# A change to a kernel

A Trainium2 kernel in Tile. Each change is traced through the code before it is run; then its result is given, and at the end why.

## The inputs

From the reference program:

~~~python
kernel_name = 'mk_decoder_preln_d1_seqx_r4_f050b2'
~~~

The reference program's inputs, by name, type and shape:

~~~text
x: float32 [2, 512, 1024]
ctx_4096: float32 [2, 1024, 1024]
L0_attn_w_in: float32 [2568, 1024]
L0_attn_conv_w: float32 [1536, 4]
L0_attn_conv_b: float32 [1536]
L0_attn_A_log: float32 [8]
L0_attn_D: float32 [8]
L0_attn_dt_bias: float32 [8]
L0_attn_w_out: float32 [1024, 1024]
L0_attn_ln1_w: float32 [1024]
L0_attn_ln2_w: float32 [1024]
L0_attn_gate_w: float32 [3584, 1024]
L0_attn_up_w: float32 [3584, 1024]
L0_attn_down_w: float32 [1024, 3584]
L0_xattn_x1_scale: float32 [1]
L0_xattn_x1_zp: float32 [1]
L0_xattn_x2_scale: float32 [1]
L0_xattn_x2_zp: float32 [1]
L0_ffn_w1: float32 [3584, 1024]
L0_ffn_mean_w1: float32 [3584, 1024]
L0_ffn_w2: float32 [1024, 3584]
L0_ffn_mean_w2: float32 [1024, 3584]
L0_ffn_w3: float32 [3584, 1024]
L0_ffn_mean_w3: float32 [3584, 1024]
~~~

## The kernel

This version passes the check below. Parts that the changes do not touch are left out, as marked.

~~~python
from contextlib import ExitStack, nullcontext
import numpy as np
import concourse.bass as bass
import concourse.bacc as bacc
import concourse.tile as tile
from concourse import mybir
from concourse.bass_utils import run_bass_kernel_spmd
from concourse.masks import make_identity
F32 = mybir.dt.float32
BF16 = mybir.dt.bfloat16
AF = mybir.ActivationFunctionType
ALU = mybir.AluOpType
# ... lines 13 to 16 left out
L = 512
D = 1024
KC = D // P
NT = NB * L // P
TPB = L // P
# ... lines 22 to 33 left out
def decoder(ctx, tc, a, out):
    nc = tc.nc
    const = ctx.enter_context(tc.tile_pool(name="const", bufs=1))
    xpool = ctx.enter_context(tc.tile_pool(name="xres", bufs=1))
# ... lines 38 to 98 left out
    def to_feature_major(name, pool, src, dst, t, w=None, tag="tr", split=True):
        c = (t % TPB) * P
        for half in range(2):
# ... lines 102 to 108 left out
            elif half == 0 or not split:
                wb = w[:, half * 4 : half * 4 + 4].unsqueeze(2).to_broadcast([P, 4, P])
# ... lines 111 to 129 left out
        nc.vector.tensor_scalar(de2, off["x2"], float(D), None, ALU.mult)
# ... lines 131 to 152 left out
    def add(out_, x, y):
        return nc.vector.tensor_tensor(out_, x, y, ALU.add)
# ... lines 155 to 177 left out
    psum = ctx.enter_context(tiles_waited(name="bank", bufs=1, space=PSUM))
    def bank(k, name, shape=(P, 512)):
        return psum.tile(list(shape), F32, tag=f"k{k}", name=name)
    class BlockProduct:
        def __init__(self, places, pl, name, A, B, copied=lambda ins: None):
            self.places, self.pl, self.name, self.A, self.B = places, pl, name, A, B
            self.banks = {}
            self.copied = copied
        def mm(self, x, i, onto=False):
            if x not in self.banks:
                self.banks[x] = bank(self.places["abcd".index(x)], f"{self.name}{x}")
            for k in range(4):
                nc.tensor.matmul(
                    self.banks[x], self.A[i][:, k, :], self.B[i][:, k, :],
                    start=not onto and k == 0, stop=k == 3, skip_group_check=onto,
                )
        def t(self, x):
            return self.pl["p1" if x in ("p1", "c11") else "tmp"].tile([P, L], F32, tag="tmp", name=f"{self.name}{x}")
        def begin(self):
            self.mm("a", 1)
            self.p1 = self.t("p1")
            self.copied(nc.scalar.copy(self.p1, self.banks["a"]).ins)
        def c11(self):
            self.mm("a", 2, True)
        def others(self, then=lambda: None):
            ps = self.banks
            u2, u3, c22 = (self.t(x) for x in ("u2", "u3", "c22"))
            self.mm("b", 6)
            add(u2, self.p1, ps["b"])
            self.mm("c", 5)
            self.mm("d", 4)
            self.mm("b", 7, True)
            add(u3, self.p1, ps["b"])
# ... lines 211 to 213 left out
            self.mm("c", 3, True)
            self.last = nc.vector.tensor_tensor(u2, u2, ps["c"], ALU.add).ins
# ... lines 216 to 219 left out
    def down_blocks(b, t, fix=lambda fn: fn()):
        b12, b11, b21, b22 = (b[:, i, :] for i in range(4))
        t1, t2, t3, t4 = (t[:, i, :] for i in range(4))
        fix(lambda: sub(t3, b22, b12))
        fix(lambda: sub(t1, b12, b11))
        fix(lambda: sub(t2, b22, t1))
        fix(lambda: sub(t4, b21, t2))
    def hidden_blocks(h):
        a11, a12, a22, a21, s2, s3, s4 = (h[:, i, :] for i in range(7))
        on_dve(lambda: sub(s3, a11, a21))
        on_dve(lambda: add(a21, a21, a22))
        on_dve(lambda: sub(s2, a21, a11))
        on_dve(lambda: sub(s4, a12, s2))
    def gate_up(pl, i, after=None):
# ... lines 234 to 238 left out
    def ordered(last_, fn):
        with tc.issue_after(last_[0]) if last_ and last_[0] else nullcontext():
            ins = fn().ins
        if last_:
            last_[:] = [ins]
        return ins
    def on_act(fn):
        return ordered(act_last, fn)
    def on_dve(fn):
        return ordered(dve_last, fn)
    def on_pe(fn):
        with tc.issue_after(pe_last[0]) if pe_last and pe_last[0] else nullcontext():
            fn()
        if pe_last:
            pe_last[:] = [last_on(mybir.EngineType.PE)]
    def last_on(engine):
        return next(ins for ins in reversed(traced) if ins.engine == engine)
    def in_turn(*parts):
        for part in parts:
            with tc.issue_after(last["pe"]) if "pe" in last else nullcontext():
                part()
            last["pe"] = last_on(mybir.EngineType.PE)
    POOLS = dict(t8=1, w=2, w1=2, raw=2, ap=1, hp=1, o1=1, o12=2, o67=1, px=2, s23=1, s4=2, y12=1, y67=1, y54=1, ex=1, b4=2, t4=1)
    def open_pools(g, name, names, counts={}, **kw):
        return {x: g.enter_context(tiles_waited(name=f"{name}{x}", bufs=counts.get(x, POOLS[x]), **kw)) for x in names}
    def first_two(name, act, pl, i, gw, uw, banks):
        O = pl["o12" if "o12" in pl else "o1"].tile([P, 2, 2, L], F32, tag="o", name=f"{name}o12_{i}")
        ps = []
        def step(p, x, w):
            if not p:
                ps.append(bank(banks[x], f"{name}a{x}_{i}"))
# ... lines 270 to 275 left out
            on_pe(product)
            on_act(lambda: nc.scalar.copy(O[:, p, x, :], ps[x]))
        return O, [lambda p=p, x=x, w=w: step(p, x, w) for p in range(2) for x, w in enumerate((gw, uw))]
# ... lines 279 to 283 left out
    class SecondDiffs:
# ... lines 285 to 296 left out
        def step(self, at):
# ... lines 298 to 315 left out
            if n < self.count:
                w = self.raw[n % 2]
                sub_ = nc.gpsimd.tensor_tensor(w, w, self.base[n % 2], ALU.subtract).ins
# ... lines 319 to 327 left out
    with ExitStack() as m:
# ... lines 329 to 338 left out
        pl = {
            "p1": proj.enter_context(tiles_waited(name="wp1", bufs=2)),
# ... lines 341 to 343 left out
        class trans:
            places = (6, 7)
            @classmethod
            def tile(cls, shape, _, tag, name):
                turn[0] += 1
                return bank(cls.places[turn[0] % len(cls.places)], name, shape)
# ... lines 350 to 352 left out
        dps = bank(3, "dps", (P, NT, HEADS))
        def first_stats(t):
            st = small.tile([P, 2, 6], F32, tag="bn_s", name=f"ln1_{t}_st")
            for i in range(2):
                on_dve(lambda: nc.vector.bn_stats(st[:, i, :], xr[t][:, i * 512 : (i + 1) * 512]))
            return st
        def first_scale(t, st):
            mv = mv1[:, t, :]
            e = small.tile([P, 2], F32, tag="e2", name=f"e2_{t}")
            on_dve(lambda: nc.vector.bn_aggr(mv, st.rearrange("p a b -> p (a b)")))
            on_dve(lambda: nc.vector.tensor_scalar(e[:, 0:1], mv[:, 1:2], EPS, None, ALU.add))
            on_dve(lambda: nc.vector.scalar_tensor_tensor(e[:, 1:2], e[:, 0:1], EPS, mv[:, 1:2], ALU.mult, ALU.add))
            nc.gpsimd.tensor_tensor(r1[:, t, :], e, mhalf, ALU.pow)
        def first_rows(t):
            nb = small.tile([P, 1], F32, tag="nb", name=f"nb1_{t}")
            r = r1[:, t, 1:2]
            on_dve(lambda: nc.vector.scalar_tensor_tensor(nb, mv1[:, t, 0:1], -1.0, r, ALU.mult, ALU.mult))
# ... lines 370 to 372 left out
        def first_turned(t):
            c, h1 = (t % TPB) * P, h1s.pop(t)
            for half in range(2):
# ... lines 376 to 380 left out
                if half == 0:
                    on_dve(lambda: nc.vector.tensor_tensor(d, ps, ln1[:, :4].unsqueeze(2).to_broadcast([P, 4, P]), ALU.mult))
# ... lines 383 to 402 left out
        blocks = [
            BlockProduct(
                (top, 1, 2, 3), pl, f"p0{i}", {1: w[:, :4, :P], 2: w[:, 4:, :P]}, halves,
                lambda ins: diffs2.step(ins) if diffs2 else None,
            )
            for i, (top, w) in enumerate(zip((0, 4, 5), ws))
# ... lines 409 to 424 left out
        def second(t):
            in_turn(beside.pop(0), lambda: first_turned(t), lambda: dt_product(t))
        norms(TPB, TPB, second)
        normed = dve_last[0]
        for x in (act_last, dve_last):
            x.clear()
        nc.vector.scalar_tensor_tensor(nb1, mv1[:, :, 0], -1.0, r1[:, :, 0], ALU.mult, ALU.mult)
        with tc.issue_after(normed):
            blocks[0].A = weight_blocks(sp, "p00", ws[0])
# ... lines 434 to 437 left out
        with tc.issue_after(normed):
            for i in (1, 2):
                blocks[i].A = weight_blocks(sp, f"p0{i}", ws[i])
            quant_terms()
        raw2 = xpool.tile([P, 2, D], F32, tag="x6", name="raw2")
# ... lines 443 to 449 left out
        def time_steps():
            nc.vector.tensor_tensor(dv, dps, dtb.unsqueeze(1).to_broadcast([P, NT, HEADS]), ALU.add)
# ... lines 452 to 465 left out
            nc.vector.tensor_tensor(da, dt, aneg.unsqueeze(1).to_broadcast([P, NT, HEADS]), ALU.mult)
            aps = bank(6, "aps", (P, 4, P))
# ... lines 468 to 470 left out
            cps = bank(7, "cps", (P, 4, P))
# ... lines 472 to 475 left out
        def room(o, n, nm):
            if n not in o:
                pool, shape = {"x": (xb, [P, L]), "B": (xb, [P, L]), "C": (cp, [P, HPG, L]), "z": (zp, [P, HPG, L])}[n]
                o[n] = pool.tile(shape, F32, tag=n, name=f"m{n}{nm}")
            return o[n]
        def projected(g, i, block):
            block.B = B1
            four = block.others() if block.banks else block.whole()
            while to_turn:
                to_turn.pop(0)()
            if i < 3:
                c11 = block.t("c11")
                diffs2.step(nc.scalar.copy(c11, four[0]).ins)
                four = (c11,) + four[1:]
            for j, b, src in ((0, 0, four[0]), (1, 1, four[3]), (1, 0, four[2]), (0, 1, four[1])):
                o, nm = got[g][b], f"{g}{b}"
                if i >= 3:
                    at = nc.scalar.activation(room(o, "z", nm)[:, 2 * (i - 3) + j, :], src, AF.Silu)
                    if (j, b) == (0, 0):
                        diffs2.step(at.ins)
# ... lines 496 to 505 left out
                if i == 0:
                    key = ("xt", "Bt")[j]
                    o[key] = xb.tile([P, TPB, P], F32, tag=key, name=f"m{key}{nm}")
                    def turned(src=dst, dst=o[key], nm=f"tp{g}_{j}_{b}"):
                        tp = bank(4, nm, (P, TPB, P))
# ... lines 511 to 514 left out
        def project(g, *tiles):
            for i in tiles:
                w = load_win(g, i)
                A = weight_blocks(sp, f"p{g}{i}", w)
                projected(g, i, BlockProduct((0, 1, 2, 3), pl, f"p{g}{i}", A, B1, diffs2.step))
        def scan_chunk(g, b, c, o, state):
# ... lines 521 to 524 left out
            csb = bank(4, f"csb{nm}", (P, HPG, P))
# ... lines 526 to 539 left out
            cb = bank(6, f"cb{nm}", (P, HPG, P))
            nc.tensor.matmul(cb, o["B"][:, cols], o["C"][:, :, cols], start=True, stop=True)
# ... lines 542 to 546 left out
            y = bank(5, f"y{nm}", (P, HPG, P))
# ... lines 548 to 551 left out
            if c < TPB - 1:
# ... lines 553 to 557 left out
                st = bank(7, f"st{nm}", (P, HPG, P))
# ... lines 559 to 598 left out
        keep, more = kw[:, :4, :], kw[:, 4:, :]
        (b11, b12), (b21, b22) = wo
        a11, a12, a21, a22 = (got[g][b]["z"] for b, g in ((0, 0), (0, 1), (1, 0), (1, 1)))
        A = {1: a11, 2: a12, 3: s2, 4: a22, 5: a11, 6: s2, 7: a21}
        B = {1: b11, 2: b21, 3: b22, 4: t2, 5: b11, 6: t2, 7: b12}
# ... lines 604 to 610 left out
        def tokens(fn, out_, x, y):
            for c in range(TPB):
                cs_ = slice(c * P, c * P + P)
                fn(out_[:, :, cs_], x[:, :, cs_], y[:, :, cs_])
        count = [0]
        def out_tile(p, t, use):
            ps = bank(count[0] % 4, f"op{p}_{t}")
            count[0] += 1
            for k in range(4):
                nc.tensor.matmul(
                    ps, A[p][:, k, t * P : t * P + P], B[p][:, k, :], start=(k == 0), stop=(k == 3)
                )
            use(t, ps)
        def out_product(p, use):
            for t in range(TPB):
                out_tile(p, t, use)
        def into(t, i, j, v):
            d = xr[TPB * i + t][:, 512 * j : 512 * j + 512]
            add(d, d, v)
        h2s = {}
        def finish(t):
            if t % TPB == 0:
                h2T.append(actp.tile([P, KC, L], F32, tag="act", name=f"h2T{t // TPB}"))
            h2 = h2s[t] = rows.tile([P, D], F32, tag="ra", name=f"h2_{t}")
            rr = rms_scale(f"rms2_{t}", xr[t], h2)
            nc.scalar.activation(h2, xr[t], AF.Identity, scale=rr)
        def turned(t):
            to_feature_major("h2T", trans, h2s.pop(t), h2T[t // TPB], t, ln2, split=False)
        def use1(t, ps):
            nc.scalar.copy(keep[:, t, :], ps)
            into(t, 0, 0, ps)
        def use6(t, ps):
            add(keep[:, t, :], keep[:, t, :], ps)
            add(more[:, t, :], more[:, t, :], ps)
            into(t, 0, 1, keep[:, t, :])
            into(t, 1, 0, more[:, t, :])
            into(t, 1, 1, more[:, t, :])
        def use5(t, ps):
            into(t, 0, 1, ps)
            into(t, 1, 1, ps)
        def use3(t, ps):
            into(t, 0, 1, ps)
            finish(t)
        def use4(t, ps):
            into(t, 1, 0, ps)
            finish(TPB + t)
        sub(b12, b22, b12)
        add(t2, b12, b11)
        tokens(sub, a21, a11, a21)
        out_product(1, use1)
        out_product(7, lambda t, ps: add(more[:, t, :], keep[:, t, :], ps))
        sub(b11, b22, t2)
        tokens(sub, s2, a22, a21)
        tokens(add, a11, s2, a11)
        out_product(2, lambda t, ps: into(t, 0, 0, ps))
        out_product(6, use6)
        sub(t2, b21, t2)
        tokens(sub, s2, a12, s2)
        out_product(5, use5)
        gm = ExitStack()
        mpl = open_pools(gm, "m", ("w", "w1", "s23", "s4", "o1"), side="right")
        mlp_weights = [gate_up(mpl, i) for i in (0, 1)]
        begun_m, first_m = first_two("m", h2T, mpl, 0, *mlp_weights[0], (4, 5))
        parts = [lambda t=t: out_tile(3, t, use3) for t in range(TPB)]
        parts += [lambda t=t: out_tile(4, t, use4) for t in range(TPB)]
        parts += first_m
        for n, part in enumerate(parts):
            in_turn(part)
            if 2 <= n < 2 + NT:
                in_turn(lambda: turned(n - 2))
    H, Q = NG // 2, 256
    def second_level_right(b, t2, t3, t4, fix=lambda fn: fn()):
        b11, b12, b21, b22 = (b[:, :, k : k + 2, c : c + Q] for k in (0, 2) for c in (0, Q))
        fix(lambda: sub(t3, b22, b12))
        fix(lambda: sub(b12, b12, b11))
        fix(lambda: sub(t2, b22, b12))
        fix(lambda: sub(t4, b21, t2))
        return {1: b11, 2: b21, 3: b22, 4: t4, 5: b12, 6: t2, 7: t3}
    def second_level_left(g_, u_, s1, s2, s3, s4, fix=lambda fn: fn()):
        a11, a12, a21, a22 = g_[:, :, :2], g_[:, :, 2:], u_[:, :, :2], u_[:, :, 2:]
        fix(lambda: sub(s3, a11, a21))
        fix(lambda: add(s1, a21, a22))
# ... lines 693 to 699 stand in the diff
                for k in range(2):
                    nc.tensor.matmul(
                        ps[x][:, q, :], A[i][:, q, k, :], B[i][q][:, k, :] if isinstance(B[i], tuple) else B[i][:, q, k, :],
                        start=not onto and q == 0 and k == 0, stop=k == 1, skip_group_check=onto or q > 0,
                    )
        c11, u2, u3, c22 = (O[:, :, x, c : c + Q] for x in (0, 1) for c in (0, Q))
        on_pe(lambda: mm("a", 1))
        on_act(lambda: nc.scalar.copy(p1, ps["a"]))
        copied()
        on_pe(lambda: mm("b", 6))
        on_dve(lambda: add(u2, p1, ps["b"]))
        summed()
        on_pe(lambda: mm("c", 5))
# ... lines 713 to 725 stand in the diff
    def gates(name, act, acts, g, pl, weights, down_weight, begun, ex, side, third=()):
        fix = on_dve if third else lambda fn: fn()
        act_last[:] = [None]
        dve_last[:] = [None]
        pe_last[:] = [None]
        late = []
        dram = [
            [tc.dram_tile([P, 7, 512], F32, name=f"{name}{x}d{i}") for i in range(NG)] for x in ("h", "w")
        ]
        with g:
            t23 = pl["ap"].tile([P, 2, 4, L], F32, tag="t23", name=f"{name}t23")
            t4 = pl["ap"].tile([P, 4, L], F32, tag="t4", name=f"{name}t4")
# ... lines 738 to 744 stand in the diff
                y = pl["y12"].tile([P, 3 - len(more), 2, 2, P], F32, tag="y", name=f"{name}y12_{i}")
                return second_level_left(gv, uv, uv[:, :, :2], *(y[:, j] for j in range(3 - len(more))), *more, fix=fix)
            def third_left(i, gw, uw):
# ... lines 748 to 758 stand in the diff
                    a11, a12, a21, a22 = (w[:, k : k + 4, c : c + P] for c in (0, P) for k in (0, 4))
                    two = pl["s23"].tile([P, 2, 4, P], F32, tag=x, name=f"{name}{x}{i}s")
                    four = pl["s4"].tile([P, 4, P], F32, tag=x, bufs=1 if third or x == "g" else 2, name=f"{name}{x}{i}s4")
                    fix(lambda: sub(two[:, 1], a11, a21))
                    fix(lambda: add(a21, a21, a22))
                    fix(lambda: sub(two[:, 0], a21, a11))
                    fourths.append(lambda four=four, a12=a12, two=two: sub(four, a12, two[:, 0]))
                    if not i or x == "u":
                        fix(fourths.pop())
                    s23.append(two)
                    A.append({3: four, 4: a22, 5: a21})
                y = pl["y67"].tile([P, 3, 2, 2, P], F32, tag="y", name=f"{name}y67_{i}")
                return A, second_level_left(s23[0], s23[1], s23[1][:, :, :2], *(y[:, j] for j in range(3)), fix=fix)
            fourths = []
            def take_fourths():
                while fourths:
                    on_dve(fourths.pop(0))
            coming = [weights(0, None), weights(1, None)]
            w2, stored = [down_weight(0, None)], None
            A, A67 = left(0, *coming[0])
            for i in range(NG):
                last = i == NG - 1
# ... lines 781 to 791 stand in the diff
                                nc.tensor.matmul(
                                    into[x][j], A[j][p][:, k, :], B[p][:, k, :],
                                    start=not onto and k == 0, stop=k == 3, skip_group_check=onto,
                                )
                        on_pe(column)
# ... lines 797 to 805 stand in the diff
                        if n == 2 and late:
                            for part in late:
                                part()
                            take_fourths()
                        step()
                else:
                    O12 = pl["o12" if "o12" in pl else "o1"].tile([P, 2, 2, L], F32, tag="o", name=f"{name}o12_{i}")
                    p1 = pl["px"].tile([P, 2, Q], F32, tag="p", name=f"{name}p12_{i}")
                    first, second, end = late
                    def summed():
                        second()
# ... lines 817 to 823 stand in the diff
                    c, d = (one("c", 3), one("d", 5)) if third else (one("c", 5), one("d", 4))
# ... lines 825 to 860 stand in the diff
                    onto(C22, C21, c)
                    if i:
                        d = one("d", 4)
                    blocks21 = onto(C21, C21, d)
                    one("c", 3, True)
                coming.pop(0)
                if not last:
                    with tc.issue_after(turn):
                        A, A67 = left(i + 1, *coming[0])
                        if i > 0:
                            A12 = outer_left(i + 1, *coming[0])
                if i == 1:
                    b = act[0].rearrange("p (q k) l -> p q k l", q=2)
                    B12 = second_level_right(b, *ex[3:])
                def down_sums(i=i, last=last):
                    b, sums_to, store = w2.pop(0)
                    with tc.issue_after(begin if last else turn):
                        down_blocks(b, sums_to(), fix)
                    store(dram[1][i])
                def next_weights(i=i, last=last):
                    if not last:
                        w2.append(down_weight(i + 1, stored))
# ... lines 883 to 892 stand in the diff
                if not third and not last:
                    w2.append(down_weight(i + 1, stored))
                def product(slot, o, turn=turn, h=h):
                    on_act(lambda: nc.scalar.activation(o[:, 0], o[:, 0], AF.Silu))
                    with tc.issue_after(turn):
                        nc.vector.tensor_tensor(h[:, slot, :], o[:, 0], o[:, 1], ALU.mult)
                def finished(c=c, O67=O67):
                    onto(O67[:, 0], O67[:, 0], c, on_dve)
                    on_act(lambda: nc.scalar.activation(O67[:, 0, 0], O67[:, 0, 0], AF.Silu))
                def last_product(O67=O67, h=h, last=last):
                    if not last:
# ... lines 904 to 911 stand in the diff
                    for o, _ in parts:
                        on_act(lambda: nc.scalar.activation(o[:, 0], o[:, 0], AF.Silu))
                    next_weights()
                def last_products(parts=parts, h=h):
                    for o, slot in parts:
                        on_dve(lambda: nc.vector.tensor_tensor(h[:, slot, :], o[:, 0], o[:, 1], ALU.mult))
                def put(i=i, h=h, last=last):
                    nonlocal stored
                    if last:
                        nc.sync.dma_start(dram[0][i][:, :3, :], h[:, :3, :])
                    hidden_blocks(h)
                    if last:
                        nc.sync.dma_start(dram[0][i][:, 3:, :], h[:, 3:, :])
                    else:
                        stored = nc.sync.dma_start(dram[0][i], h).ins
                if third:
                    late.extend([finished_third, last_products, put])
                else:
                    for slot, o in ((0, O12[:, 1]), (2, C22), (1, C21)):
                        product(slot, o)
                    if not last:
                        with tc.issue_after(blocks21):
                            side(lambda fn: fn())
                    late.extend([finished, last_product, put])
                if last:
                    for part in late:
                        part()
        for x in (dve_last, act_last, pe_last):
            x.clear()
        acts.close()
        return dram
    def down(name, dram, space, places, finish, work):
        with ExitStack() as g:
            ex = g.enter_context(tiles_waited(name=f"{name}ex", bufs=1))
            tmp = g.enter_context(tiles_waited(name=f"{name}ot", bufs=4))
            if space:
                g.enter_context(tiles_waited(name=f"{name}sk", bufs=1)).tile([P, space], F32, name=f"{name}sk")
            op = [g.enter_context(tiles_waited(name=f"{name}op{j}", bufs=1)) for j in range(12)]
            keep = ex.tile([P, 4, 2, Q], F32, tag="keep", name=f"{name}keep")
            for n, p in enumerate((1, 6, 2, 5, 3, 7, 4)):
                raw = {}
                for j, x in enumerate(("a11", "b11", "b22", "a22", "a21", "b12", "a12", "b21")):
                    dr, slot = (dram[0], A_SLOT[p]) if x[0] == "a" else (dram[1], B_SLOT[p])
                    k, col = (int(x[2]) - 1, int(x[1]) - 1) if x[0] == "a" else (int(x[1]) - 1, int(x[2]) - 1)
                    raw[x] = (op[places[(8 * n + j) % 12]].tile([P, H, Q], F32, tag="o", name=f"{name}{p}{x}"), dr[k * H : k * H + H], slot, col)
                order = raw if n else ("a11", "b11", "a21", "b12", "b22", "b21", "a22", "a12")
                for x in order:
                    tl, dr, slot, col = raw[x]
                    for c in range(H):
                        nc.sync.dma_start(tl[:, c, :], dr[c][:, slot, col * Q : col * Q + Q])
                a11, b11, b22, a22, a21, b12, a12, b21 = (v[0] for v in raw.values())
                s2, t2 = (ex.tile([P, H, Q], F32, tag=f"{x}e", name=f"{name}{x}{p}e") for x in "hw")
                A = {1: a11, 2: a12, 3: s2, 4: a22, 5: a11, 6: s2, 7: a21}
                B = {1: b11, 2: b21, 3: b22, 4: t2, 5: b11, 6: t2, 7: b12}
                ps = {x: bank(k, f"{name}o{p}{x}", (P, 2, Q)) for x, k in zip("abcde", (0, 2, 1, 6, 4))}
                def mm(x, i, onto=False):
                    for m in range(2):
                        for c in range(H):
                            nc.tensor.matmul(
                                ps[x][:, m, :], A[i][:, c, m * P : (m + 1) * P], B[i][:, c, :],
                                start=not onto and m == 0 and c == 0, stop=c == H - 1,
                                skip_group_check=onto or m > 0,
                            )
                def t(x):
                    return tmp.tile([P, 2, Q], F32, tag="t", name=f"{name}{p}{x}")
                def use(th, dh, v):
                    def into(i, j, v):
                        d = pairs[2 * i + th][:, :, 512 * j + Q * dh : 512 * j + Q * dh + Q]
                        add(d, d, v)
                    u = keep[:, 2 * th + dh, :, :]
                    if p == 1:
                        nc.scalar.copy(u, v)
                        into(0, 0, v)
                    elif p in (6, 7):
                        add(u, u, v)
                        for ij in ((0, 1),) if p == 6 else ((1, 0), (1, 1)):
                            into(*ij, u)
                    else:
                        for ij in {2: ((0, 0),), 5: ((0, 1), (1, 1)), 3: ((0, 1),), 4: ((1, 0),)}[p]:
                            into(*ij, v)
# ... lines 992 to 994 left out
                p1, u2, v, c12 = (t(x) for x in ("p1", "u2", "v", "c12"))
# ... lines 996 to 1000 left out
                mm("a", 1)
                nc.scalar.copy(p1, ps["a"])
                sub(b11, b22, t2)
                if n:
                    add(a11, s2, a11)
                    mm("b", 6)
                else:
                    mm("e", 7)
                    sub(s2, a22, a21)
                    add(a11, s2, a11)
                    mm("a", 2, True)
                    mm("b", 6)
                add(u2, p1, ps["b"])
# ... lines 1014 to 1016 left out
                mm("c", 5)
                add(v, u2, ps["c"])
                if n:
                    mm("a", 2, True)
# ... lines 1021 to 1023 left out
                mm("c", 3, True)
# ... lines 1025 to 1028 left out
                if n:
                    mm("e", 7)
# ... lines 1031 to 1035 left out
                mm("d", 4)
# ... lines 1037 to 1040 left out
    class Room:
        def __init__(self, *aps):
            self.aps = list(aps)
        def tile(self, shape, dtype, tag, name):
            self.aps.append(self.aps.pop(0))
            return self.aps[-1]
    def spilled(name, after=None):
# ... lines 1048 to 1070 left out
    more = pl["ex"].tile([P, 3, D], F32, tag="ex", name="mex")
# ... lines 1072 to 1080 left out
    class Diffs:
# ... lines 1082 to 1094 left out
        def step(self, dve):
# ... lines 1096 to 1098 left out
            w, b = self.raw.pop(self.n)
# ... lines 1100 to 1107 left out
    dram = gates(
        "m", h2T, acts, g, pl, lambda i, after: mlp_weights[i] if i < 2 else gate_up(pl, i, after), mlp_down,
        {0: begun_m}, ex[:3] + tuple(more[:, k, :] for k in range(3)), diffs.step,
# ... lines 1111 to 1115 left out
    class psx:
        @staticmethod
        def tile(shape, _, tag, name):
            turn[0] += 1
            return bank((3, 5, 7)[turn[0] % 3], name, shape)
# ... lines 1121 to 1127 left out
    def find_coeff():
        nc.vector.tensor_reduce(tot, sums, AX.X, ALU.add)
# ... lines 1130 to 1134 left out
    class Context:
# ... lines 1136 to 1174 left out
            nc.vector.tensor_tensor(rs, rs, s12e["x2"], ALU.mult)
# ... lines 1176 to 1190 left out
        def normed(self, t):
# ... lines 1192 to 1199 left out
            self.last = nc.scalar.activation(n, xr[t], AF.Identity, bias=nm, scale=r).ins
# ... lines 1201 to 1221 left out
    def work():
# ... lines 1223 to 1229 left out
        for _ in range(2):
            if pending:
                pending.pop(0)()
    down("m", dram, 512, (0, 1, 2, 6, 3, 4, 7, 5, 8, 9, 10, 11), ready, work)
    loads = [ins for ins in traced if ins.engine == mybir.EngineType.SP][-1]
# ... lines 1235 to 1237 left out
    def ffn_weight(i, j, after=None):
        n, base = FFN[j]
        if n == "w2":
            to = pl["b4"].tile([P, 4, 512], F32, tag="b4", name=f"fw2{i}")
# ... lines 1242 to 1257 left out
    early = [[ffn_weight(i, j) for j in (0, 1)] for i in (0, 1)]
    ctx1 = contexts[1]
    begun0, first0 = first_two("f", x3T, pl, 0, *early[0], (0, 1))
    begun1, first1 = first_two("f", x3T, pl, 1, *early[1], (2, 4))
# ... lines 1262 to 1268 left out
    pl.update(open_pools(g, "f", ("hp", "b4", "t4", "y54", "ex"), dict(b4=1)))
# ... lines 1270 to 1272 left out
    more = pl["ex"].tile([P, 3, D], F32, tag="ex", name="fex")
    third = [more[:, k].rearrange("p (q b c) -> p q b c", q=2, b=2) for k in range(3)]
    def ffn_weights(i, after):
        return early[i] if i < 2 else [ffn_weight(i, j, after) for j in (0, 1)]
# ... lines 1277 to 1290 left out
    dram = gates("f", x3T, acts, g, pl, ffn_weights, ffn_down, {0: begun0, 1: begun1}, ex, lambda dve: None, third)
    reloaded("f", xd)
    down("f", dram, 0, (9, 4, 5, 6, 2, 3, 11, 10, 7, 8, 0, 1), store, lambda: None)
def kernel(**inputs):
    f = {k.removeprefix("L0_attn_").removeprefix("L0_xattn_").removeprefix("L0_ffn_"): np.asarray(v) for k, v in inputs.items()}
# ... lines 1296 to 1329 left out
    for n, v in laid.items():
# ... lines 1331 to 1339 left out
~~~

## The check

Each version is built for the chip and then run in the instruction-level simulator with its race detector on. The run must end, and the outputs must be finite and agree with the reference within bounds. A version can fail by a data race, a semaphore race, a deadlock, NaN or inf, wrong values, a read of memory that it has not written, or a refusal by the build. The simulator fills memory that was never written with NaN and refuses most reads of bytes that still belong to an earlier tile. Tile gives a tile its slot at its first write; tiles of one tag take their slots in the order in which the code first writes them, while other ready work may be reordered; a deadlock over slots is found when the kernel is built.

## Change 1, to the kernel above

~~~diff
--- before.py
+++ after.py
@@ -693,7 +693,7 @@
         fix(lambda: sub(s2, s1, a11))
         fix(lambda: sub(s4, a12, s2))
         return {1: a11, 2: a12, 3: s4, 4: a22, 5: s1, 6: s2, 7: s3}
-    def second_level(name, banks, p1, A, B, O, copied=lambda: None, summed=lambda: None, early=False):
+    def second_level(name, banks, p1, A, B, O, copied=lambda: None, summed=lambda: None, early=False, between=lambda: None):
         ps = {x: bank(k, f"{name}{x}", (P, 2, Q)) for x, k in zip("abcd", banks)}
         def mm(x, i, onto=False):
             for q in range(2):
@@ -713,13 +713,17 @@
         if early:
             on_pe(lambda: mm("a", 2, True))
             on_act(lambda: nc.scalar.copy(c11, ps["a"]))
-        on_pe(lambda: mm("d", 4))
-        on_pe(lambda: mm("b", 7, True))
+            on_pe(lambda: mm("b", 7, True))
+            on_pe(lambda: mm("d", 4))
+        else:
+            on_pe(lambda: mm("d", 4))
+            on_pe(lambda: mm("b", 7, True))
         on_dve(lambda: add(u3, p1, ps["b"]))
         on_dve(lambda: add(c22, u3, ps["c"]))
         if not early:
             on_pe(lambda: mm("a", 2, True))
             on_act(lambda: nc.scalar.copy(c11, ps["a"]))
+        between()
         on_dve(lambda: add(u3, u3, ps["d"]))
         on_pe(lambda: mm("c", 3, True))
         on_dve(lambda: add(u2, u2, ps["c"]))
@@ -738,7 +742,8 @@
             B = act_blocks(name, act, (t23[:, 0], t23[:, 1], t4))
             ex = [x.rearrange("p (b c d) -> p b c d", b=2, c=2) for x in ex]
             B67 = second_level_right(t23, *ex[:3])
-            B12 = B54 = A54 = None
+            B12 = A54 = None
+            B54 = {}
             def outer_left(i, gw, uw):
                 gv, uv = (w[:, :, :P].rearrange("p (q k) c -> p q k c", q=2) for w in (gw, uw))
                 more = pl.get("y12_", ())
@@ -748,11 +753,10 @@
                 gv, uv = (w[:, :, P:].rearrange("p (q k) c -> p q k c", q=2) for w in (gw, uw))
                 y = pl["y54"].tile([P, 3, 2, 2, P], F32, tag="y", name=f"{name}y54_{i}")
                 return second_level_left(gv, uv, uv[:, :, :2], *(y[:, j] for j in range(3)), fix=on_dve)
-            def third_right():
-                b5, b4 = (
-                    second_level_right(b.unsqueeze(1), *(x[:, q : q + 1] for x in third), fix=on_dve) for q, b in enumerate((B[5], B[4]))
-                )
-                return {j: (b5[j][:, 0], b4[j][:, 0]) for j in b5}
+            def third_right(q):
+                b = second_level_right(B[(5, 4)[q]].unsqueeze(1), *(x[:, q : q + 1] for x in third), fix=on_dve)
+                for j, x in b.items():
+                    B54[j] = B54.get(j, ()) + (x[:, 0],)
             def left(i, gw, uw):
                 s23, A = [], []
                 for x, w in (("g", gw), ("u", uw)):
@@ -781,11 +785,11 @@
                 X, Y = ((0, 1, 2, 3), (4, 5, 6, 7))[:: 1 if i % 2 else -1]
                 more = third and i > 1
                 if more:
-                    X, Y, Z = ([(4 + 14 * (i - 2) + o + j) % 8 for j in range(6)] for o in (0, 4, 8))
+                    X, Y, Z = ([(14 * (i - 2) + o + j) % 8 for j in range(6)] for o in (0, 4, 8))
                     X, Y = X[:4], Y[:4]
                 def one(x, p, onto=False, into={}):
                     if not onto:
-                        into[x] = [bank((Z if more else X)["ccdd".index(x) + j], f"{name}{i}{x}{p}{j}") for j in range(2)]
+                        into[x] = [bank(((Z if more else X) + Y)["ccddee".index(x) + j], f"{name}{i}{x}{p}{j}") for j in range(2)]
                     for j in range(2):
                         def column():
                             for k in range(4):
@@ -797,9 +801,8 @@
                     return into[x]
                 if i in begun:
                     O12 = begun[i]
-                    for part in late:
-                        part()
-                    take_fourths()
+                    if late:
+                        late.pop(0)()
                 elif i < 2:
                     O12, steps = first_two(name, act, pl, i, *coming[0], X)
                     for n, step in enumerate(steps):
@@ -817,7 +820,9 @@
                         take_fourths()
                     second_level(f"{name}m{i}", X, p1, A12, B12, O12, first, summed)
                     end()
-                if late:
+                    if third and i == 2:
+                        third_right(1)
+                if late and i not in begun:
                     begin = last_on(mybir.EngineType.DVE)
                     late.clear()
                 if i == 0:
@@ -825,36 +830,35 @@
                 p1 = pl["px"].tile([P, 2, Q], F32, tag="p", name=f"{name}p67_{i}")
                 O67 = pl["o67"].tile([P, 2, 2, L], F32, tag="o", name=f"{name}o67_{i}")
                 def summed67(i=i, O12=O12):
-                    nonlocal A54, B54
+                    nonlocal A54
+                    for part in late:
+                        part()
+                    late.clear()
+                    take_fourths()
                     side(on_dve)
                     if i > 1:
                         on_dve(lambda: add(O12[:, 1], O12[:, 0], O12[:, 1]))
                     if third:
-                        if i == 2:
-                            B54 = third_right()
                         if i > 1:
                             A54 = third_left(i, *coming[0])
                         on_act(lambda: nc.scalar.activation(O12[:, 1, 0], O12[:, 1, 0], AF.Silu))
                 second_level(f"{name}n{i}", Y, p1, A67, B67, O67, summed=summed67)
                 on_dve(lambda: add(O67[:, 0], O12[:, 0], O67[:, 0]))
+                def onto(o, u, v, fix=lambda fn: fn().ins):
+                    for j in range(2):
+                        ins = fix(lambda: add(o[:, j], u[:, j], v[j]))
+                    return ins
                 turn = on_dve(lambda: add(O67[:, 1], O67[:, 0], O67[:, 1]))
                 h = pl["hp"].tile([P, 7, L], F32, tag="h", name=f"{name}h{i}")
                 if third:
                     turn = on_dve(lambda: nc.vector.tensor_tensor(h[:, 0, :], O12[:, 1, 0], O12[:, 1, 1], ALU.mult))
-                def onto(o, u, v, fix=lambda fn: fn().ins):
-                    for j in range(2):
-                        ins = fix(lambda: add(o[:, j], u[:, j], v[j]))
-                    return ins
                 C12, C22, C21 = O67[:, 0], O12[:, 0], O67[:, 1]
                 if more:
                     c = one("c", 3)
                 elif third:
                     if i:
                         c, d = one("c", 3), one("d", 5)
-                    onto(C12, C12, c)
-                    onto(C12, C12, d)
-                    onto(C22, C21, d)
-                    onto(C21, C21, one("c", 4))
+                    e = one("e", 4)
                 else:
                     if i:
                         c = one("c", 5)
@@ -883,10 +887,15 @@
                 if not third and i + 2 < NG:
                     coming.append(weights(i + 2, stored))
                 if more:
-                    onto(C12, C12, c, on_dve)
                     p1 = pl["px"].tile([P, 2, Q], F32, tag="p", name=f"{name}p54_{i}")
-                    second_level(f"{name}r{i}", Z[2:], p1, A54, B54, O12, summed=down_sums, early=True)
+                    second_level(f"{name}r{i}", Z[2:], p1, A54, B54, O12, summed=lambda: onto(C12, C12, c, on_dve), early=True, between=down_sums)
                 else:
+                    if third:
+                        onto(C12, C12, c, on_dve)
+                        onto(C12, C12, d, on_dve)
+                        onto(C22, C21, d, on_dve)
+                        if i:
+                            third_right(0)
                     down_sums()
                 if third and i + 2 < NG:
                     coming.append(weights(i + 2, stored))
@@ -904,8 +913,10 @@
                         side(on_dve)
                     on_dve(lambda: nc.vector.tensor_tensor(h[:, 3, :], O67[:, 0, 0], O67[:, 0, 1], ALU.mult))
                 parts = ((C12, 3), (C22, 2), (C21, 1))
-                def finished_third(parts=parts, more=more, C12=C12, C22=C22, C21=C21, O12=O12, next_weights=next_weights):
-                    if more:
+                def finished_third(parts=parts, more=more, C12=C12, C22=C22, C21=C21, O12=O12, next_weights=next_weights, e=third and not more and e):
+                    if not more:
+                        onto(C21, C21, e, on_dve)
+                    else:
                         on_dve(lambda: add(C12, C12, O12[:, 0]))
                         on_dve(lambda: add(C22, C22, C21))
                         on_dve(lambda: add(C21, C21, O12[:, 1]))
~~~

### Trace

**Step 1. The hunks in order.**
- `second_level` gains `between`. With `early`, `mm("b", 7, True)` goes before `mm("d", 4)`. `between()` runs before `add(u3, u3, ps["d"])`.
- `B54` starts as a dict.
- `third_right(q)` fills one half of `B54`, writing in place into `B[5]` or `B[4]` and into `third[k][:, q:q+1]`.
- The bank base for `more` drops by 4. `one` takes banks from `(Z or X) + Y` and gains a pair "e".
- A trip in `begun` now runs only `late.pop(0)()`.
- `third_right(1)` runs at i == 2 after `second_level` m2. `late.clear()` is skipped for begun trips.
- `summed67` runs what is left in `late`, then `take_fourths`.
- `onto` is defined earlier. Product 4 goes to `e`.
- The sums over `c` and `d` move behind `left(i + 1)`. `third_right(0)` runs at i == 1.
- For `more`, `down_sums` moves to `between` and the sum of `c` to `summed`.
- `finished_third` adds `e` into C21 when `more` is false.

**Step 2. Order inside `second_level`.** Products b and d have their own banks, so swapping `mm("b", 7, True)` and `mm("d", 4)` changes no sum. `add(u2, p1, ps["b"])` is written before the second b product and `add(u3, p1, ps["b"])` after it, so each reads the intended partial sum. Both operands of `u3 + d` are written before `between()`. This closes.

**Step 3. Banks.**
- i=0: X=(4,5,6,7), Y=(0,1,2,3). c is on 4,5, d on 6,7, n0 on 0..3, e on 0,1.
- i=1: X=(0,1,2,3), Y=(4,5,6,7). n1 is on 4..7, c on 0,1, d on 2,3, e on 4,5.
- i=2: m2 is on 0..3, n2 on 4..7, c on 0,1, r2 on `Z[2:]` = 2,3,4,5.
- i=3: m3 is on 6,7,0,1, n3 on 2..5, c on 6,7, r3 on 0..3.

Could a bank wait for a consumer queued later? n1 needs 4..7, and the sums of c and d of trip 0 are on the Vector chain at the end of trip 0. Trip 1's c needs 0,1, held by e of trip 0; that is read by `onto(C21, C21, e, on_dve)` in `late.pop(0)()`, before n1. e of trip 1 is read in `first`, the `copied` of m2, while m2 itself uses only 0..3; n2 follows. c of trip 2 is read in r2's `summed`, before m3. No bank closes a cycle.

**Step 4. The value of `e` and the sums.** `e=third and not more and e` is evaluated when `finished_third` is defined. For an empty `third` it stops before `e`; for i > 1 it gives False and the branch is not taken; for i = 0, 1 `e` was just bound. `onto(C22, C21, d, on_dve)` still reads C21 before e is added, as the old order did. The numbers are kept.

**Step 5. `third_right` halves.** `B[5]` is altered at i == 1, after `one("d", 5)`. `B[4]` is altered at i == 2, after trip 1's `one("e", 4)`. Later trips reach these products only through `B54`. The q=0 entry is appended first and q=1 second, so each tuple is (5, 4), indexed by `B[i][q]`. `act_blocks` is left out, so aliasing between its blocks cannot be read; the printed lines show none. Both halves exist before r2.

**Step 6. `down_sums` and its weights.** Trip 1's entry in `w2` comes from `next_weights` inside `finished_third` of trip 0, run by `late.pop(0)()`. Trip 2's comes through m2's `first`. Each is appended before its `w2.pop(0)`. `begin` is used only when `last`, and trips 2 and 3 set it. This closes.

**Step 7. Fourths.** `left(1)` leaves the g block's `sub(four, a12, two[:, 0])` pending. `take_fourths` in n1's `summed67` issues it before `one("c", 3)` of trip 1. The write precedes the read.

**Step 8. The delayed `late` parts against the slots.** In the "f" call begun is {0, 1}. At i=1, `late` holds `finished_third`, `last_products` and `put` of trip 0. The first runs at once; the other two wait for `summed67`.

The h slot: `hp=1`. `put` of trip 0 is traced in `summed67`, and h of trip 1 is first written by the later `on_dve` into `h[:, 0, :]`. That order works.

The O67 slot: `POOLS` has `o67=1`, and each trip takes `pl["o67"].tile(..., tag="o")`. When is O67 of trip 1 first written, compared with the last reads of O67 of trip 0? `second_level` runs `on_pe(lambda: mm("a", 1))`, the copy to `p1` (pool px), `on_pe(lambda: mm("b", 6))`, then `on_dve(lambda: add(u2, p1, ps["b"]))`, and only then `summed()`. Here u2 is a slice of `O`, which is O67 of trip 1, so this add is the tile's first write and takes its slot.

`last_products` of trip 0 runs inside that `summed()`. Its `parts` hold C12 = `O67[:, 0]` and C21 = `O67[:, 1]` of trip 0, and it reads them by `on_dve`.

`on_dve` puts each instruction behind the previous through `tc.issue_after(last_[0])`, and `dve_last[:] = [None]` switches the chain on. Thus these reads are held behind the add to u2. With one slot, the add waits for the release of O67 of trip 0, whose accessors include those reads, and the reads wait for the add. That is a cycle on every schedule.

Before the change, all of `late` ran ahead of n1, so one slot sufficed. In trips 2 and 3, `first`, `summed` and `end` still all run before `second_level` n, so those trips do not meet it. The "m" call has only trip 0 in begun, with `late` empty.

**Step 9. What could open the cycle.** `open_pools` takes `counts.get(x, POOLS[x])`. The call that opens o67 for "f" stands in left-out lines and could pass a larger count. The printed `pl.update(open_pools(..., dict(b4=1)))` does not name o67, so the default of 1 is the only printed figure.

**Step 10. Weighing.** Banks, sums, fourths and weight order hold. The O67 slot is the one fault found, and with `o67=1` it is certain: u2 of n1 and `last_products` of trip 0 wait on each other. The forecast is a deadlock over slots, found at the build, with the unseen pool count as the remaining doubt.

Verdict before the run: it deadlocks (chance of passing: 19 in 100).

### Result

The version deadlocked.

~~~text
DeadlockException: Deadlock detected!
Tile fx4_10136 (needed by I-10137, InstDMACopy from kernel.py::1071) is waiting for a slot of tag 'x4' of pool 'xres' (bufs=1); all of that tag's slots are held by fpl2_7402.
Tile fx6_10138 (needed by I-10139, InstDMACopy from kernel.py::1071) is waiting for a slot of tag 'x6' of pool 'xres' (bufs=1); all of that tag's slots are held by fpl3_7404.
Tile fx0_10132 (needed by I-10133, InstDMACopy from kernel.py::1071) is waiting for a slot of tag 'x0' of pool 'xres' (bufs=1); all of that tag's slots are held by fpl0_7398.
Tile fx2_10134 (needed by I-10135, InstDMACopy from kernel.py::1071) is waiting for a slot of tag 'x2' of pool 'xres' (bufs=1); all of that tag's slots are held by fpl1_7400.
Tile fo67_1_7600 (needed by I-7614, InstTensorTensor from kernel.py::154) is waiting for a slot of tag 'o' of pool 'fo67' (bufs=1); all of that tag's slots are held by fo67_0_7498.
If the tiles on a line above must be live at the same time, raise bufs= for their tag or give some of them another tag.
  line 1346, in kernel: with tile.TileContext(nc) as tc:
~~~

## Trying a fix

Step 8 found it: `fo67_1_7600` is the O67 tile of trip 1, first written by `add(u2, p1, ps["b"])`, and `fo67_0_7498` is trip 0's, still awaiting `last_products` inside `summed67`. The `bufs=1` in the message settles the pool count that step 9 left open.

~~~diff
--- before.py
+++ after.py
@@ -804,4 +804,5 @@
                     if late:
                         late.pop(0)()
+                        late.pop(0)()
                 elif i < 2:
                     O12, steps = first_two(name, act, pl, i, *coming[0], X)
~~~

Both readers of trip 0's O67 now precede trip 1's first write of that tag, so one slot suffices. Only `put` stays in `summed67`, still ahead of trip 1's write to `h[:, 0, :]`, and the fourths stay there too. No tile or bank is added. The waiting `x0` to `x6` tiles likely follow from the same stall. The remaining risk is a second fault in left-out lines that the deadlock hid. Chance of passing: 85 in 100.

The patched version passed the check.

The pass shows that it is enough to trace trip 0's `last_products` before n1; the slot itself asks only that its reads come before n1's `add(u2, p1, ps["b"])`. The patched version was not run on a chip. The patch cures the fault and adds no order that the kernel before the change lacked. It gives up one part of the delay, that of `last_products`; `put` and the fourths still wait for `summed67`. A second `o67` slot in `POOLS` would also break this cycle, at the cost of space; no run tested it or whether the space is there. That `x0` to `x6` only followed was a guess at left-out lines, which the pass fits. No run tested the other hunks alone.

## Why change 1 failed

With one slot, every reader of the old tile must be able to finish before the new tile's first write. The slot count comes from the message, the ordered Vector issue from `issue_after` in the code. Before the change, the begun branch ran all of `late` ahead of n1, which kept the reads in front of that write.

On a chip. The build stops while the instructions are being ordered, so no program exists and nothing reaches a chip.

The trace in hindsight. Step 8 decided it: the order of u2's first write and `summed()` is what the message bears out. The banks in step 3 recount as well: Z is 0 to 5 for i=2 and 6, 7, 0, 1, 2, 3 for i=3, so r2 on 2 to 5 and r3 on 0 to 3 stand.

Step 9's doubt is settled by the message. Step 5's open point, aliasing in `act_blocks`, rested on left-out lines; the patched version keeps the `third_right` hunks and passes the check.

To carry over. When deferred readers of a one-slot tile are moved into a callback, find the next tile's first write under that tag; if the readers are held behind that write, by an ordered engine chain as here or by any other dependency, the slot can never be freed.
